# A change to a kernel

A Trainium2 kernel in Tile for eight cores. Each change is traced through the code before it is run; then its result is given, and at the end why.

## The inputs

From the reference program:

~~~python
kernel_name = 'mk_sandwich_d1_jaxref_r2_f2e052'
~~~

The reference program's inputs, by name, type and shape, before any split over the cores:

~~~text
L0_attn_x: bfloat16 [1, 8192, 512]
L0_attn_in_W: bfloat16 [512, 512]
L0_attn_in_b: bfloat16 [512]
L0_attn_log_dt: bfloat16 [512]
L0_attn_C: bfloat16 [512, 32, 2]
L0_attn_log_A_real: bfloat16 [512, 32]
L0_attn_A_imag: bfloat16 [512, 32]
L0_attn_D_skip: bfloat16 [512]
L0_attn_glu_W: bfloat16 [1024, 512]
L0_attn_glu_b: bfloat16 [1024]
L0_attn_out_W: bfloat16 [512, 512]
L0_attn_out_b: bfloat16 [512]
L0_ffn_gate_w1: bfloat16 [512, 512]
L0_ffn_gate_b1: bfloat16 [512]
L0_ffn_gate_w2: bfloat16 [8, 512]
L0_ffn_gate_b2: bfloat16 [8]
L0_ffn_W1: bfloat16 [2048, 512]
L0_ffn_b1: bfloat16 [2048]
L0_ffn_W2: bfloat16 [512, 2048]
L0_ffn_b2: bfloat16 [512]
L0_ffn_TW1: bfloat16 [8, 2048, 512]
L0_ffn_Tb1: bfloat16 [8, 2048]
L0_ffn_TW2: bfloat16 [8, 512, 2048]
L0_ffn_Tb2: bfloat16 [8, 512]
~~~

## The kernel

This version passes the check below. Parts that the changes do not touch are left out, as marked.

~~~python
import math
import concourse.bass as bass
from concourse import mybir
from concourse.libnrt import PhysicalAddress, get_dma_mask_from_physical, logical_to_physical_core_id
AF = mybir.ActivationFunctionType
ALU = mybir.AluOpType
AX = mybir.AxisListType
BF = mybir.dt.bfloat16
F32 = mybir.dt.float32
I32 = mybir.dt.int32
GROUPS = [list(range(8))]
CORES = ("core_a", "core_b", "hbm")
MAGIC = 12582912.0
TWO_PI = 6.283185
EPS = 1e-5
def input_shard_spec():
    return {
        "L0_attn_x": (None, CORES, None),
        "L0_attn_log_dt": (CORES,),
        "L0_attn_in_b": (CORES,),
        "L0_attn_C": (CORES, None, None),
        "L0_attn_log_A_real": (CORES, None),
# ... lines 23 to 29 left out
def kernel(tc, ins, outs):
    nc = tc.nc
    V, S, G, PE, SP = nc.vector, nc.scalar, nc.gpsimd, nc.tensor, nc.sync
    out = outs[0]
    I = {k.replace("L0_", ""): v for k, v in ins.items()}
    with (
        tc.sbuf_pool(name="persist", bufs=1) as pp,
        tc.psum_pool(name="psum", bufs=8) as ps,
        tc.tile_pool(name="dram", bufs=1, space=bass.MemoryType.DRAM) as dp,
    ):
        def bank(name, dt=F32):
            return ps.tile([128, 512] if dt == F32 else [128, 1024], dt, name=name, tag="bank")
        def rsqrt(y, v, t, V=V):
            V.tensor_scalar(t.bitcast(I32), v.bitcast(I32), 1, None, ALU.arith_shift_right)
            V.tensor_scalar(y.bitcast(I32), t.bitcast(I32), -1.0, float(0x5F3759DF), ALU.mult, ALU.add)
            for _ in range(2):
                V.scalar_tensor_tensor(t, y, -0.5, y, ALU.mult, ALU.mult)
                V.tensor_tensor(t, t, v, ALU.mult)
                V.scalar_tensor_tensor(y, t, 1.5, y, ALU.add, ALU.mult)
        def powh(y, v):
            G.tensor_tensor(y, v, mh[:, 0:1].to_broadcast(list(y.shape)), ALU.pow)
        def fill(n):
            fb_ = bank("fill")
            for _ in range(n):
                PE.matmul(fb_[:], idb[:], xt[:, 0], start=True, stop=True)
        mh = pp.tile([128, 1], F32, name="mh")
        G.memset(mh[:], -0.5)
        xt = pp.tile([128, 8, 512], BF, name="xt")
        xn = pp.tile([128, 8, 512], BF, name="xn")
        x1 = pp.tile([128, 8, 512], BF, name="x1")
        xn1T = pp.tile([128, 4, 1024], BF, name="xn1T")
        gluT = pp.tile([128, 4, 1024], BF, name="gluT")
        outT = pp.tile([128, 4, 512], BF, name="outT")
        gw1T = pp.tile([128, 4, 512], BF, name="gw1T")
        mv = pp.tile([128, 8, 2], F32, name="mv")
        idb = pp.tile([128, 128], BF, name="idb")
        rev = pp.tile([128, 128], BF, name="rev")
        nidb = pp.tile([128, 128], BF, name="nidb")
        sel = pp.tile([64, 2, 128], F32, name="sel")
        onesr = pp.tile([128, 128], BF, name="onesr")
        onesf = pp.tile([128, 128], F32, name="onesf")
        e0r = pp.tile([1, 128], BF, name="e0r")
        e0c = pp.tile([128, 1], F32, name="e0c")
        hsg = pp.tile([128, 4, 4], F32, name="hsg")
        gw2T = pp.tile([128, 4, 8], F32, name="gw2T")
        x_src = I["attn_x"][0].rearrange("(j p) f -> p j f", p=128)
        with tc.sbuf_pool(name="conv", bufs=1) as cp:
            T0 = cp.tile([128, 64, 128], BF, name="T0")
            F = cp.tile([128, 32, 128], BF, name="F")
            Pm = cp.tile([128, 32, 2, 3, 32], BF, name="Pm")
            Lm = cp.tile([128, 32, 128], BF, name="Lm")
            Qb = cp.tile([128, 32, 128], BF, name="Qb")
            rot = cp.tile([128, 2, 32, 64], BF, name="rot")
            Rt = cp.tile([128, 32, 64], F32, name="Rt")
            U = cp.tile([128, 8, 2, 4, 64], BF, name="U", tag="U")
            par = cp
            Cb = par.tile([64, 32, 2], BF, name="Cb")
            larb = par.tile([64, 32], BF, name="larb")
            aimb = par.tile([64, 32], BF, name="aimb")
            ldtb = par.tile([64, 1], BF, name="ldtb")
            Dsk = par.tile([1, 64], BF, name="Dsk")
            inb = par.tile([128, 64], BF, name="inb")
# ... lines 92 to 95 left out
            inN = par.tile([128, 4, 512], BF, name="inN", tag="nat", bufs=3)
# ... lines 97 to 101 left out
            ramp = par.tile([128, 128], BF, name="ramp")
            mask = par.tile([128, 32], BF, name="mask")
            G.iota(ramp[0:64], pattern=[[1, 128]], base=0, channel_multiplier=0, allow_small_or_imprecise_dtypes=True)
            G.memset(ramp[64:128], 1.0)
            G.memset(mask[:], 0.0)
# ... lines 107 to 110 left out
            for h in range(2):
                G.affine_select(sel[:, h].rearrange("c (k p) -> c k p", k=4), sel[:, h].rearrange("c (k p) -> c k p", k=4),
                                pattern=[[0, 4], [-2, 32]], compare_op=ALU.not_equal, fill=1.0, base=-h, channel_multiplier=1)
            G.memset(idb[:], 0.0)
            G.affine_select(idb[:], idb[:], pattern=[[-1, 128]], compare_op=ALU.not_equal, fill=1.0, base=0, channel_multiplier=1)
            G.memset(rev[:], 0.0)
            G.affine_select(rev[:], rev[:], pattern=[[1, 128]], compare_op=ALU.not_equal, fill=1.0, base=-127, channel_multiplier=1)
# ... lines 118 to 129 left out
            zer = par.tile([64, 128], BF, name="zer")
# ... lines 131 to 133 left out
            kpad = [dp.tile([16, 256], BF, name=f"kpad{q}") for q in range(4)]
            for q in range(4):
                SP.dma_start(out=kpad[q][:, 0:127], in_=zer[0:16, 0:127])
            def load_nat(rows):
                t = par.tile([128, 4, 512], BF, name="nat", tag="nat", bufs=3)
                SP.dma_start(out=t[:], in_=rows.rearrange("(c p) f -> p c f", p=128))
                return t
            nglu = [load_nat(I["attn_glu_W"][512 * hf:512 * hf + 512, :]) for hf in range(2)]
            nout = load_nat(I["attn_out_W"][:])
            gw2n = par.tile([8, 512], BF, name="gw2n")
            SP.dma_start(out=gw2n[:], in_=I["ffn_gate_w2"][:])
            vb = par.tile([12, 128], BF, name="vb")
            SP.dma_start(out=vb[0:8], in_=I["attn_glu_b"][:].rearrange("(c p) -> c p", p=128))
            SP.dma_start(out=vb[8:12], in_=I["ffn_gate_b1"][:].rearrange("(c p) -> c p", p=128))
            gb2 = pp.tile([128, 8], BF, name="gb2")
            SP.dma_start(out=gb2[:], in_=I["ffn_gate_b2"][:].partition_broadcast(128))
            ob = pp.tile([128, 512], BF, name="ob")
            SP.dma_start(out=ob[:], in_=I["attn_out_b"][:].partition_broadcast(128))
            bcol = pp.tile([128, 12], F32, name="bcol")
# ... lines 153 to 159 left out
            def sm(w=32, n=1):
                _c[0] += 1
                return chn.tile([64, n, w] if n > 1 else [64, w], F32, name=f"sm{_c[0]}")
            def tt(o, a, b, op):
                V.tensor_tensor(o, a, b, op)
# ... lines 165 to 168 left out
            XA = chn.tile([64, 2, 32], F32, name="XA")
            X = chn.tile([64, 5, 2, 32], F32, name="X")
            stats = lnp.tile([128, 8, 6], F32, name="stats")
            rs1 = lnp.tile([128, 3, 8], F32, name="rs1")
            rsx = pp.tile([128, 8], F32, name="rsx")
            inT = lnp.tile([128, 4, 512], BF, name="inT")
            def ln_stats(t):
                V.bn_stats(stats[:, t], xt[:, t])
                V.bn_aggr(mv[:, t], stats[:, t])
            def ln_scale(half):
                h4 = slice(4 * half, 4 * half + 4)
                V.tensor_scalar(rs1[:, 0, h4], mv[:, h4, 1], EPS, None, ALU.add)
                powh(rs1[:, 1, h4], rs1[:, 0, h4])
            side = []
            class Inter:
                def __getattr__(self, n):
                    fn = getattr(V, n)
                    def call(*args, **kw):
                        r = fn(*args, **kw)
                        if side:
                            side.pop(0)()
                        return r
                    return call
            W = Inter()
            def tc_(o, x, y, op):
                W.tensor_tensor(o, x, y, op)
            def later(fn, *args, **kw):
                side.append(lambda: fn(*args, **kw))
            class Later:
                def __getattr__(self, n):
                    return lambda *a_, **k_: later(getattr(V, n), *a_, **k_)
            L = Later()
            def later_stats(t):
                later(V.bn_stats, stats[:, t], xt[:, t])
                later(V.bn_aggr, mv[:, t], stats[:, t])
            def later_scale(half):
                h4 = slice(4 * half, 4 * half + 4)
                later(V.tensor_scalar, rs1[:, 0, h4], mv[:, h4, 1], EPS, None, ALU.add)
                rsqrt(rs1[:, 1, h4], rs1[:, 0, h4], rs1[:, 2, h4], V=L)
# ... lines 208 to 234 left out
            for h in range(2):
                PE.matmul(ra[:, 64 * h:64 * h + 64], sel[:, h], xa, start=True, stop=True)
            for h in range(2):
                PE.matmul(ra[64 * h:64 * h + 64, 128:160], xa, sel[:, h, 0:32], start=True, stop=True)
            isum = chn.tile([128, 2, 4], F32, name="isum")
            for c in range(4):
                ijk = lnp.tile([128, 512], BF, name="ijk", tag="ijk", bufs=2)
                S.activation(ijk[:], inN[:, c], AF.Copy, accum_out=isum[:, 0, c:c + 1])
            lhE = par.tile([64, 128], BF, name="lhE")
            ahi = par.tile([64, 128], BF, name="ahi")
            rr = par.tile([128, 32], F32, name="rr")
# ... lines 246 to 273 left out
            W.tensor_copy(Lc[:, 1], Xc[:, 1])
            def cmul(o, p, qr, qi, conj=False, eng=W):
                eng.tensor_tensor(T1[:], p[:], qr.unsqueeze(1).to_broadcast([64, 2, 32]), ALU.mult)
                eng.tensor_tensor(T2[:], p[:], qi.unsqueeze(1).to_broadcast([64, 2, 32]), ALU.mult)
                eng.tensor_tensor(o[:, 0], T1[:, 0], T2[:, 1], ALU.add if conj else ALU.subtract)
                if conj:
                    eng.tensor_tensor(o[:, 1], T1[:, 1], T2[:, 0], ALU.subtract)
                else:
                    eng.tensor_tensor(o[:, 1], T2[:, 0], T1[:, 1], ALU.add)
            N1, N2, Z = sm(32, 2), sm(32, 2), sm(32, 2)
            cmul(N1, Xc, Lc[:, 0], Lc[:, 1])
            cmul(N2, N1, Cf[:, 0], Cf[:, 1])
            uss = [lnp.tile([128, 8, 4, 64], BF, name="us", tag="us", bufs=2) for _ in range(2)]
            xTs = {}
            def x_flip(t0):
                pt = bank("pt", BF)
                for k, t in enumerate((t0, t0 + 1)):
                    for dc in range(4):
                        PE.transpose(pt[:, (k * 4 + dc) * 128:(k * 4 + dc + 1) * 128], xt[:, t, dc * 128:(dc + 1) * 128], rev[:])
                xTs[t0] = pt
            def x_evac(t0):
                xT = lnp.tile([128, 2, 4, 128], BF, name="xT", tag="xT", bufs=4)
                S.copy(xT[:].rearrange("p a b c -> p (a b c)"), xTs[t0][:])
                xTs[t0] = xT
            def in_proj(t):
                up = bank("up")
                for dc in range(4):
                    PE.matmul(up[:], xTs[t & ~1][:, t & 1, dc], inT[:, dc], start=dc == 0, stop=dc == 3)
                ups[t] = up
            ups = {}
            def in_scale(t):
                S.activation(uss[t // 4][:, :, t % 4, :], ups[t][:].rearrange("p (s c) -> p s c", s=8), AF.Copy, scale=rs1[:, 1, t:t + 1])
            def a2a_u(half):
                dst = U[:, :, half].rearrange("p r j h -> p r (j h)")
                with tc.collective(replica_groups=GROUPS, shared_outs=[U[:]], sems=1) as cc:
                    inc = cc.remote_dma_broadcast_einops(dst, uss[half][:].rearrange("p s j h -> p s (j h)"), remote_sem=cc.sems[0], rearrange="R p S f -> S p R f")
                    cc.wait_inc(cc.sems[0], inc, acquire=[U[:]])
            for half in range(2):
                pt = bank("pt", BF)
                for dd in range(2):
                    for oc in range(4):
                        dc = half * 2 + dd
                        PE.transpose(pt[:, (dd * 4 + oc) * 128:(dd * 4 + oc + 1) * 128], inN[:, oc, dc * 128:(dc + 1) * 128], idb[:])
                S.copy(inT[:, 2 * half:2 * half + 2].rearrange("p a b -> p (a b)"), pt[:])
            x_flip(0)
            x_evac(0)
# ... lines 320 to 322 left out
            def e_table(g):
                ep = bank("ep")
                PE.matmul(ep[:], lhE[:], Lm[0:64, 4 * g:4 * g + 4].rearrange("p a b -> p (a b)"), start=True, stop=True)
                S.activation(F[:, 4 * g:4 * g + 4].rearrange("p a b -> p (a b)"), ep[:], AF.Exp)
            lhs = par.tile([128, 3, 128], BF, name="lhs")
# ... lines 328 to 330 left out
            Gb = par.tile([128, 4, 8, 18], BF, name="Gb")
# ... lines 332 to 335 left out
            def permute_glu(hf):
                npt[hf] = par.tile([128, 4, 512], BF, name=f"np{hf}", tag="np_", bufs=2)
                for oc in range(4):
                    G.tensor_copy(npt[hf][:, oc].rearrange("p (q r k) -> p q r k", q=4, r=8),
                                  nglu[hf][:, oc].rearrange("p (r q k) -> p q r k", r=8, q=4))
# ... lines 341 to 350 left out
            warm = par.tile([1, 1], F32, name="warm")
            sc0 = par.tile([1, 1], F32, name="sc0")
            G.memset(sc0[:], 0.0)
            S.activation(warm[:], sc[0:1, 0, 0:1], AF.Sin)
            cmul(Z, N2, ar2[:], ai2[:], conj=True)
            m2, iz, it, ct = sm(), sm(), sm(), sm()
            tc_(T1[:], Z[:], Z[:], ALU.mult)
# ... lines 358 to 360 left out
            H, HR, HT, SG = sm(32, 3), sm(32, 3), sm(32, 3), sm()
# ... lines 362 to 373 left out
            def tap_weights():
                Dc, Gc, Dm2 = sm(32, 2), sm(32, 2), sm()
                L.tensor_tensor(H[:, 2], m2[:], iz[:], ALU.mult)
                rsqrt(HR[:, 2], H[:, 2], HT[:, 2], V=L)
                L.tensor_tensor(Dm2[:], H[:, 2], ena[:], ALU.mult)
                L.tensor_tensor(Dc[:], H[:, 0:2], Dm2[:].unsqueeze(1).to_broadcast([64, 2, 32]), ALU.mult)
                cmul(Gc, Dc, cosb[:], sinb[:], conj=True, eng=L)
                L.tensor_copy(X[:, 3], Gc[:])
                L.tensor_tensor(H[:, 2], H[:, 2], HR[:, 2], ALU.mult)
                L.tensor_copy(X[:, 4], dup(H[:, 2]))
# ... lines 384 to 391 left out
            def group(i):
                q, k = divmod(i, 4)
                if k < 2:
                    g = 2 * q + k
                    return lhs[:, 0], Lm[:, 4 * g:4 * g + 4].rearrange("p a b -> p (a b)")
                return lhs[:, k - 1], Lm[:, 8 * q:8 * q + 8, 0:64]
            def g_outer(i):
                l, rhs = group(i)
                bk[i] = bank("vp")
                PE.matmul(bk[i][:], l, rhs, start=True, stop=True, skip_group_check=True)
            def g_round(i):
                rb = par.tile([128, 512], BF, name="rb", tag="rb", bufs=3)
                V.tensor_scalar(rb[:], bk[i][:], MAGIC, MAGIC, ALU.add, ALU.subtract)
                PE.matmul(bk[i][:], nidb[:], rb[:], start=False, stop=True, skip_group_check=True)
            def g_sin(i):
                q, k = divmod(i, 4)
                if k < 2:
                    bk[i, "s"] = par.tile([128, 512], BF, name="sn", tag="sn", bufs=3)
                    dst = bk[i, "s"][:]
                else:
                    dst = rot[:, k - 2, 8 * q:8 * q + 8].rearrange("p a b -> p (a b)")
                S.activation(dst, bk[i][:], AF.Sin, scale=TWO_PI)
            def g_mul(i):
                q, k = divmod(i, 4)
                p8 = slice(8 * q, 8 * q + 8)
                if k < 2:
                    fg = F[:, 8 * q + 4 * k:8 * q + 4 * k + 4].rearrange("p a b -> p (a b)")
                    V.tensor_tensor(fg, fg, bk[i, "s"][:], ALU.mult)
                elif k == 3:
                    G.tensor_tensor(rot[:, :, p8], rot[:, :, p8], Dr[:, p8].unsqueeze(1).unsqueeze(3).to_broadcast([128, 2, 8, 64]), ALU.mult)
            tapbk = {}
            def tap_pe(q):
                kp = bank("kp")
                PE.matmul(kp[0:16, 0:128], Dsk[:, 16 * q:16 * q + 16], e0r[:], start=True, stop=False)
                gq = Gb[:, q].rearrange("p k x -> p (k x)")
                for k in range(8):
                    PE.matmul(kp[0:16, 0:128], gq[:, 16 * k:16 * k + 16], F[:, 8 * q + k], start=False, stop=k == 7)
                pt = bank("pt", BF)
                for k in range(8):
                    PE.transpose(pt[:, k * 128:(k + 1) * 128], F[:, 8 * q + k], idb[:])
                tapbk[q] = (pt, kp)
            def tap_out(q):
                kp = tapbk[q][1]
                kT = par.tile([16, 128], BF, name="kT", tag="kT", bufs=2)
                S.copy(kT[:], kp[0:16, 0:128])
                SP.dma_start(out=kpad[q][:, 127:255], in_=kT[:])
                p8 = slice(8 * q, 8 * q + 8)
# ... lines 439 to 445 left out
            def tap_act(q):
                pt, kp = tapbk[q]
                p8 = slice(8 * q, 8 * q + 8)
                src = pt[:].rearrange("p (a h c n) -> p (a h) c n", a=8, h=2, c=2)
                dst = Pm[:, p8].rearrange("p a h c n -> p (a h) c n")
                S.activation(dst[:, :, 0], src[:, :, 1], AF.Copy, scale=-1.0)
                S.copy(dst[:, :, 1], src[:, :, 0])
            def tap_dve(q):
                p8 = slice(8 * q, 8 * q + 8)
                dst = Pm[:, p8].rearrange("p a h c n -> p (a h) c n")
                (V if q in (0, 3) else G).tensor_copy(dst[:, :, 2], dst[:, :, 0])
            Dr = par.tile([128, 32], F32, name="Dr")
            def tap_spread():
                rg = bank("rg")
                for k in range(2):
                    for h in range(2):
                        PE.matmul(rg[64 * h:64 * h + 64, 32 * k:32 * k + 32], X[:, 3 + k].rearrange("p c n -> p (c n)"), sel[:, h, 0:32], start=True, stop=True)
                V.tensor_copy(Gb[0:64, :, :, 0], rg[0:64, 0:32].rearrange("p (q k) -> p q k", q=4))
                V.tensor_copy(Gb[64:128, :, :, 1], rg[64:128, 0:32].rearrange("p (q k) -> p q k", q=4))
                V.tensor_copy(Dr[:], rg[:, 32:64])
            def xs(k0, k1):
                return X[:, k0:k1].rearrange("p k c n -> p k (c n)")
            rp = bank("rp")
            for h in range(2):
                PE.matmul(rp[:, 0:384].rearrange("p (k h x) -> p h k x", k=3, h=2)[:, h], sel[:, h], xs(0, 3), start=True, stop=True)
            in_proj(2)
            hi = par.tile([128, 3, 128], BF, name="hi")
            S.copy(hi[:].rearrange("p k f -> p (k f)"), rp[:, 0:384])
            in_scale(1)
            x_evac(4)
# ... lines 476 to 520 left out
            yT = late.tile([128, 4, 1024], BF, name="yT")
            st = [dict() for _ in range(4)]
            ws = lambda n: late.tile([128, 512], BF, name=n, tag=n, bufs=4 if n[0] == "w" else 2)
            def ublk(h):
                return U[:, :, :, :, h].rearrange("p r a j -> p (r a j)")
            def rots(q):
                return (rot[:, k, 8 * q:8 * q + 8].rearrange("p a b -> p (a b)") for k in range(2))
            def u_bias(q, part=(slice(0, 2),)):
                for a_ in part:
                    uq = U[:, :, a_, :, 16 * q:16 * q + 16].rearrange("p r j h -> p r j h" if q == 0 else "p r a j h -> p (r a j) h")
                    G.tensor_tensor(uq, uq, inb[:, 16 * q:16 * q + 16].unsqueeze(1).to_broadcast([128, 64, 16]) if q else
                                    inb[:, 0:16].unsqueeze(1).unsqueeze(1).to_broadcast([128, 8, 4, 16]), ALU.add)
            def state_in(q):
                sp0, sp1 = bank("sp0"), bank("sp1")
                for k in range(8):
                    pr = 8 * q + k
                    for h2 in range(2):
                        o = slice(64 * h2, 64 * h2 + 64)
                        PE.matmul(sp0[o, 64 * k:64 * k + 64], Pm[:, pr, h2, 1:3].rearrange("p c n -> p (c n)"), ublk(2 * pr + h2), start=True, stop=True)
                        PE.matmul(sp1[o, 64 * k:64 * k + 64], Pm[:, pr, h2, 0:2].rearrange("p c n -> p (c n)"), ublk(2 * pr + h2), start=True, stop=True)
                st[q]["s"] = (sp0, sp1)
            def state_rot(q):
                sp0, sp1 = st[q]["s"]
                t1, t2 = ws("t1"), ws("t2")
                cq, sq = rots(q)
                V.tensor_tensor(t1[:], sp0[:], cq, ALU.mult)
                V.tensor_tensor(t2[:], sp1[:], sq, ALU.mult)
                st[q]["t"] = (t1, t2)
            def scan(q):
                (t1, t2), cq_sq = st[q]["t"], rots(q)
                cq, sq = cq_sq
                z, w1, w2 = ws("z"), ws("w1"), ws("w2")
                V.tensor_tensor(t1[:], t1[:], t2[:], ALU.add)
                V.tensor_tensor_scan(z[:], Rt[:, 8 * q:8 * q + 8].rearrange("p a b -> p (a b)"), t1[:], 0.0, ALU.mult, ALU.add)
                V.tensor_tensor(w1[:], z[:], cq, ALU.mult)
                V.tensor_tensor(w2[:], z[:], sq, ALU.mult)
                st[q]["w"] = (w1, w2)
            def near(q):
                yp = [bank("yp0"), bank("yp1")]
                for k in range(8):
                    for h2 in range(2):
                        h = 2 * (8 * q + k) + h2
                        PE.matmul(yp[h2][:, 64 * k:64 * k + 64], T0[:, h], ublk(h), start=k == 0, stop=False, skip_group_check=True)
                st[q]["y"] = yp
            def far(q):
                yp, (w1, w2) = st[q]["y"], st[q]["w"]
                for k in range(8):
                    pr = 8 * q + k
                    for h2 in range(2):
                        o = slice(64 * h2, 64 * h2 + 64)
                        PE.matmul(yp[h2][:, 64 * k + 1:64 * k + 64], F[o, pr], w1[o, 64 * k:64 * k + 63], start=False, stop=False, skip_group_check=True)
                        PE.matmul(yp[h2][:, 64 * k + 1:64 * k + 64], Qb[o, pr], w2[o, 64 * k:64 * k + 63], start=False, stop=True, skip_group_check=True)
                ys = late.tile([128, 8, 8, 16], BF, name="ys", tag="ys", bufs=2)
                for h2 in range(2):
                    dst = ys[:].rearrange("p s j (k h) -> p h k s j", h=2)[:, h2]
                    S.activation(dst, yp[h2][:].rearrange("p (k s j) -> p k s j", k=8, s=8), AF.Gelu)
                yr = late.tile([128, 8, 8, 16], BF, name="yr", tag="yr", bufs=2)
# ... lines 578 to 582 left out
            def collect(q):
                yl = late.tile([128, 8, 8, 16], BF, name="yl", tag="yl", bufs=2)
                for i, (j0, j1) in enumerate(((0, 4), (4, 8)) if q == 3 else ((0, 8),)):
                    pt = bank("pt", BF)
                    V.tensor_copy(yl[:, j0:j1], st[q]["r"][:].rearrange("p r j k -> p j r k")[:, j0:j1])
                    for j in range(j0, j1):
                        PE.transpose(pt[:, j * 128:(j + 1) * 128], yl[:, j].rearrange("p r k -> p (r k)"), idb[:])
                    src, dst = pt[:, 128 * j0:128 * j1], yT[:, q, 128 * j0:128 * j1]
                    last["yT"] = V.tensor_copy(dst, src) if q == 1 or i else S.copy(dst, src)
            def prep_glu(hf, q2_):
                pt = bank("pt", BF)
                for dq in range(2):
                    q = 2 * q2_ + dq
                    for oc in range(4):
                        PE.transpose(pt[:, (dq * 4 + oc) * 128:(dq * 4 + oc + 1) * 128], npt[hf][:, oc, 128 * q:128 * q + 128], idb[:])
                S.copy(gluT[:, 2 * q2_:2 * q2_ + 2, 512 * hf:512 * hf + 512], pt[:].rearrange("p (a b) -> p a b", a=2))
            def prep_out():
                osum = late.tile([128, 8], F32, name="osum")
                for half in range(2):
                    pt = bank("pt", BF)
                    for k in range(2):
                        for dblk in range(4):
                            oc = 2 * half + k
                            PE.transpose(pt[:, (k * 4 + dblk) * 128:(k * 4 + dblk + 1) * 128], nout[:, dblk, oc * 128:(oc + 1) * 128], idb[:])
                    for k in range(2):
                        oc = 2 * half + k
                        S.activation(outT[:, oc], pt[:, 512 * k:512 * k + 512], AF.Copy, accum_out=osum[:, oc:oc + 1])
                last["osum"] = osum
            def center_out():
                osum = last["osum"]
                V.tensor_scalar(osum[:, 4:8], osum[:, 0:4], 1.0 / 512, None, ALU.mult)
                for oc in range(4):
                    V.tensor_scalar(outT[:, oc], outT[:, oc], osum[:, 4 + oc:5 + oc], None, ALU.subtract)
            ngw = load_nat(I["ffn_gate_w1"][:])
            def prep_gate():
                for half in range(2):
                    pt = bank("pt", BF)
                    for k in range(2):
                        for oc in range(4):
                            dc = 2 * half + k
                            PE.transpose(pt[:, (k * 4 + oc) * 128:(k * 4 + oc + 1) * 128], ngw[:, oc, dc * 128:(dc + 1) * 128], idb[:])
                    last["gw", half] = pt
            def gate_evac():
                for half in range(2):
                    V.tensor_copy(gw1T[:, 2 * half:2 * half + 2].rearrange("p a b -> p (a b)"), last["gw", half][:])
            def prep_bias():
                pt = bank("pt", BF)
                for oc in range(4):
                    PE.transpose(pt[:, oc * 8:oc * 8 + 8], gw2n[:, oc * 128:(oc + 1) * 128], idb[0:8, 0:8])
                PE.transpose(pt[:, 32:44], vb[:], idb[0:12, 0:12])
                V.tensor_copy(gw2T[:].rearrange("p a b -> p (a b)"), pt[:, 0:32])
                V.tensor_copy(bcol[:], pt[:, 32:44])
# ... lines 635 to 657 left out
                        u_bias(q + 1)
                    tap_act(q)
                if 0 <= q - 1 < 4:
                    state_in(q - 1)
                if 0 <= q - 2 < 4:
                    scan(q - 2)
                if q == 0:
                    for k in range(4, 8):
                        g_outer(k)
                    for k in range(4, 6):
                        g_round(k)
                        g_sin(k)
                if q < 4:
                    tap_dve(q)
                if 0 <= q - 1 < 4:
                    state_rot(q - 1)
                if 0 < q < 3:
                    g_outer(i + 4)
                    g_outer(i + 5)
                    g_outer(i + 6)
                    g_outer(i + 7)
                if 0 < q < 4:
                    prep_glu((q - 1) // 2, (q - 1) % 2)
                if q == 5:
                    break
                if q >= 3:
                    near(q - 3)
                    far(q - 3)
            near(2)
            far(2)
            prep_out()
            near(3)
            far(3)
            prep_bias()
            S.activation(warm[:], sc0[:], AF.Sigmoid)
            collect(0)
            collect(1)
            center_out()
            prep_glu(1, 1)
            collect(2)
            prep_gate()
            fill(2)
            collect(3)
            gate_evac()
            vT = cp.tile([128, 4, 1024], BF, name="vT", tag="U")
            def glu(th_, oc):
                ts_ = slice(512 * th_, 512 * th_ + 512)
                zg, za = bank("zg"), bank("za")
                for q in range(4):
                    PE.matmul(zg[:], gluT[:, q, 512 + 128 * oc:640 + 128 * oc], yT[:, q, ts_], start=q == 0, stop=q == 3)
                for q in range(4):
                    PE.matmul(za[:], gluT[:, q, 128 * oc:128 * oc + 128], yT[:, q, ts_], start=q == 0, stop=q == 3)
                sg_ = late.tile([128, 512], BF, name="sg_", tag="z", bufs=2)
                S.activation(sg_[:], zg[:], AF.Sigmoid, bias=bcol[:, 4 + oc:5 + oc])
                V.scalar_tensor_tensor(vT[:, oc, ts_], za[:], bcol[:, oc:oc + 1], sg_[:], ALU.add, ALU.mult)
            ss = late.tile([128, 8, 8], F32, name="ss")
            zrow = pp.tile([128, 1], F32, name="zrow")
            V.memset(zrow[:], 0.0)
            rps = {}
            def out_mm(t0):
                for t in (t0, t0 + 1):
                    r = bank("r")
                    rps[t] = r
                    PE.matmul(r[:], idb[:], xn[:, t], start=True, stop=False)
                    for oc in range(4):
                        PE.matmul(r[:], vT[:, oc, 128 * t:128 * t + 128], outT[:, oc], start=False, stop=oc == 3)
                    jk = late.tile([128, 512], BF, name="jk", tag="t1", bufs=2)
                    S.activation(jk[:], r[:], AF.Square, accum_out=ss[:, 0, t:t + 1])
            def out_cov(t):
                jv = late.tile([128, 512], BF, name="jv", tag="t2", bufs=2)
                V.scalar_tensor_tensor(jv[:], rps[t][:], 2.0 / 512, xt[:, t], ALU.mult, ALU.mult, accum_out=ss[:, 1, t:t + 1])
            def cols(t0):
                return (ss[:, i, t0:t0 + 2] for i in range(8))
            def ln_a(t0):
                so, sx, vo, r1, tm, v2, r2, u = cols(t0)
                V.tensor_scalar(vo, so, 1.0 / 512, EPS, ALU.mult, ALU.add)
                powh(r1, vo)
            def ln_b(t0):
                so, sx, vo, r1, tm, v2, r2, u = cols(t0)
                V.scalar_tensor_tensor(u, so, 1.0 / 512, r1, ALU.mult, ALU.mult)
                V.tensor_tensor(u, u, sx, ALU.add)
                V.tensor_tensor(u, u, r1, ALU.mult)
                V.scalar_tensor_tensor(v2, u, EPS, mv[:, t0:t0 + 2, 1], ALU.add, ALU.add)
                V.tensor_scalar(v2, v2, EPS, None, ALU.max)
                powh(r2, v2)
            def ln_c(t0, part=(0, 1)):
                if 0 in part:
                    rps[-t0 - 1] = late.tile([128, 2, 512], BF, name="xq", tag="ys", bufs=2)
                xq = rps[-t0 - 1]
                for k in part:
                    t = t0 + k
                    V.scalar_tensor_tensor(x1[:, t], rps[t][:], ss[:, 3, t:t + 1], xt[:, t], ALU.mult, ALU.add)
                    V.tensor_scalar(xq[:, k], x1[:, t], mv[:, t, 0:1], ss[:, 6, t:t + 1], ALU.subtract, ALU.mult)
            def out_ln(t0):
                out_cov(t0)
                out_cov(t0 + 1)
                ln_a(t0)
                ln_b(t0)
                ln_c(t0)
            def flip(t0, apart=False):
                xq = rps[-t0 - 1]
                pt = bank("pt", BF)
                for k in range(2):
                    for dc in range(4):
                        PE.transpose(pt[:, dc * 256 + k * 128:dc * 256 + k * 128 + 128], xq[:, k, dc * 128:(dc + 1) * 128], idb[:])
                    if apart:
                        S.copy(xn1T[:, :, 128 * (t0 + k):128 * (t0 + k) + 128], pt[:].rearrange("p (a b) -> p a b", a=4)[:, :, 128 * k:128 * k + 128])
                if not apart:
                    S.copy(xn1T[:, :, 128 * t0:128 * t0 + 256], pt[:].rearrange("p (a b) -> p a b", a=4))
            def gate(t0, split=False):
                for oc in range(4):
                    hp = bank("hp")
                    for dc in range(4):
                        PE.matmul(hp[:, 0:256], gw1T[:, dc, 128 * oc:128 * oc + 128], xn1T[:, dc, 128 * t0:128 * t0 + 256], start=dc == 0, stop=dc == 3)
                    jk = late.tile([128, 512], BF, name="jk", tag="t1", bufs=2)
                    if split and oc % 2:
                        V.scalar_tensor_tensor(jk[:, 0:256], hp[:, 0:256], bcol[:, 8 + oc:9 + oc], zrow[:].to_broadcast([128, 256]), ALU.add, ALU.max,
                                               accum_out=hsg[:, oc, t0 // 2:t0 // 2 + 1])
                        continue
                    S.activation(jk[:, 0:256], hp[:, 0:256], AF.Relu, bias=bcol[:, 8 + oc:9 + oc], accum_out=hsg[:, oc, t0 // 2:t0 // 2 + 1])
            obs = late.tile([128, 2], F32, name="obs")
            V.tensor_reduce(obs[:, 0:1], ob[:], AX.X, ALU.add)
            V.tensor_scalar(obs[:, 1:2], obs[:, 0:1], 1.0 / 512, None, ALU.mult)
            V.tensor_scalar(ob[:], ob[:], obs[:, 1:2], None, ALU.subtract)
            for t in range(8):
                V.tensor_scalar(xn[:, t], xt[:, t], mv[:, t, 0:1], rsx[:, t:t + 1], ALU.subtract, ALU.mult)
                G.tensor_tensor(xn[:, t], xn[:, t], ob[:], ALU.add)
            gps = {}
            def gate_sum(gi):
                if gi == 0:
                    gps["gp"] = bank("gp")
                for oc in range(4):
                    PE.matmul(gps["gp"][:, 0:8], hsg[:, oc, gi:gi + 1].to_broadcast([128, 128]), gw2T[:, oc], start=gi + oc == 0, stop=gi + oc == 6,
                              skip_group_check=True)
            glu(0, 0)
            for oc in range(1, 4):
                glu(0, oc)
            glu(1, 0)
            out_mm(0)
            out_ln(0)
            out_mm(2)
            glu(1, 1)
            flip(0)
            out_ln(2)
            glu(1, 2)
            glu(1, 3)
            flip(2)
            out_mm(4)
            out_cov(4)
            out_cov(5)
            ln_a(4)
            out_mm(6)
            out_cov(6)
            ln_b(4)
            out_cov(7)
            ln_a(6)
            ln_c(4, (0,))
            ln_b(6)
            ln_c(4, (1,))
            gate(0)
            gate(2)
            flip(4)
            ln_c(6)
            gate(4)
            for gi in range(2):
                gate_sum(gi)
            flip(6, apart=True)
            gate_sum(2)
            gate(6, split=True)
            ms_cm.__exit__(None, None, None)
            late_cm.__exit__(None, None, None)
        with tc.sbuf_pool(name="ffn", bufs=1, reuse_waits="tile") as fp:
            def after(send):
                tc.add_manual_dep(send.ins, last["yT"].ins.name, mybir.DependencyInfo(mybir.DependencyClass.Sync, mybir.DependencyReason.DATA),
                                  reason="bulk weight loads follow the last activation exchange")
            tw1 = fp.tile([128, 9, 2, 512], BF, name="tw1", tag="tw1")
            tw2 = fp.tile([128, 9, 4, 256], BF, name="tw2", tag="tw2")
            after(SP.dma_start(out=tw1[:, 8], in_=I["ffn_W1"][:].rearrange("(k p) h -> p k h", p=128)))
            after(SP.dma_start(out=tw2[:, 8], in_=I["ffn_W2"][:].rearrange("(c p) f -> p c f", p=128)))
            after(SP.dma_start(out=tw1[:, 0:8].rearrange("p e k h -> p (e k) h"), in_=I["ffn_TW1"][:].rearrange("e (k p) h -> p (e k) h", p=128)))
            after(SP.dma_start(out=tw2[:, 0:8].rearrange("p e c f -> p (e c) f"), in_=I["ffn_TW2"][:].rearrange("e (c p) f -> p (e c) f", p=128)))
            tb1 = fp.tile([9, 2048], BF, name="tb1")
            tb2 = fp.tile([128, 512], BF, name="tb2")
            G.memset(tb2[:], 0.0)
            epsc = fp.tile([128, 1], F32, name="epsc")
            G.memset(epsc[:], EPS)
            SP.dma_start(out=tb1[0:8], in_=I["ffn_Tb1"][:])
            SP.dma_start(out=tb1[8:9], in_=I["ffn_b1"][:].unsqueeze(0))
            SP.dma_start(out=tb2[0:8], in_=I["ffn_Tb2"][:])
            SP.dma_start(out=tb2[8:9], in_=I["ffn_b2"][:].unsqueeze(0))
            ms2_cm = tc.manual_schedule(engines={mybir.EngineType.PE, mybir.EngineType.DVE})
            ms2_cm.__enter__()
            mps = {}
            def chunk(i, e, hc):
                return tw1[:, e, i, 128 * hc:128 * hc + 128] if i < 2 else tw2[:, e, hc, 128 * (i - 2):128 * (i - 2) + 128]
            def base_merge(i):
                mps[i] = bank("mp")
                for hc in range(4):
                    PE.matmul(mps[i][:, 128 * hc:128 * hc + 128], chunk(i, 8, hc), idb[:], start=hc == 0, stop=False, skip_group_check=True)
            def merge(i):
                for e in range(8):
                    for hc in range(4):
                        PE.matmul(mps[i][:, 128 * hc:128 * hc + 128], chunk(i, e, hc), gd[:, e], start=False, stop=e == 7, skip_group_check=True)
                return mps[i]
            base_merge(0)
            base_merge(1)
            gate_sum(3)
            gp = gps["gp"]
            base_merge(2)
            base_merge(3)
            fill(5)
            gs = fp.tile([128, 8], F32, name="gs")
            V.tensor_copy(gs[:], gp[:, 0:8])
            gr = fp.tile([128, 8, 8], F32, name="gr")
            with tc.collective(replica_groups=GROUPS, shared_outs=[gr[:]], sems=1) as cc:
                inc = cc.remote_dma_broadcast_einops(gr[:], gs[:], remote_sem=cc.sems[0], repeat="R p f -> S p R f")
                cc.wait_inc(cc.sems[0], inc, acquire=[gr[:]])
            gx = fp.tile([128, 9], F32, name="gx")
            V.tensor_reduce(gx[:, 0:8], gr[:].rearrange("p r e -> p e r"), AX.X, ALU.add)
            V.scalar_tensor_tensor(gx[:, 0:8], gx[:, 0:8], 1.0 / 8192, gb2[:], ALU.mult, ALU.add)
            V.memset(gx[:, 8:9], 1.0)
            gd = fp.tile([128, 8, 128], BF, name="gd")
            for e in range(8):
                V.tensor_scalar(gd[:, e], idb[:], gx[:, e:e + 1], None, ALU.mult)
            m1 = [fp.tile([128, 8, 4, 128], BF, name=f"m1_{k}", tag=f"m1_{k}") for k in range(2)]
            m2_ = [fp.tile([128, 8, 512], BF, name=f"m2_{k}") for k in range(2)]
            def gather(dst, src):
                with tc.collective(replica_groups=GROUPS, shared_outs=[dst], sems=1) as cc:
                    inc = cc.remote_dma_broadcast_einops(dst, src, remote_sem=cc.sems[0], repeat="R p f -> S p R f")
                    cc.wait_inc(cc.sems[0], inc, acquire=[dst])
            for k in range(2):
                mp = merge(k)
                ms = fp.tile([128, 512], BF, name="ms", tag="ms", bufs=4)
                V.tensor_copy(ms[:], mp[:])
                gather(m1[k][:].rearrange("p r a b -> p r (a b)"), ms[:])
            gtp = bank("gtp")
            PE.matmul(gtp[0:9, 0:1], gx[:], e0c[:], start=True, stop=True)
            gcol = fp.tile([9, 1], BF, name="gcol")
            grep = fp.tile([128, 128], BF, name="grep")
            G.memset(grep[:], 0.0)
            V.tensor_copy(gcol[:], gtp[0:9, 0:1])
            V.tensor_copy(grep[0:9], gtp[0:9, 0:1].to_broadcast([9, 128]))
            bp = bank("bp")
            for k in range(2):
                for R in range(8):
                    f0 = 256 * R + 128 * k
                    PE.matmul(bp[:, 8 * k + R:8 * k + R + 1], tb1[:, f0:f0 + 128], gcol[:], start=True, stop=True)
            mb1 = fp.tile([128, 16], F32, name="mb1")
            V.tensor_copy(mb1[:], bp[:, 0:16])
            msum = fp.tile([128, 4], F32, name="msum")
            for k in range(2):
                mp = merge(2 + k)
                mf = fp.tile([128, 512], F32, name="mf", tag="mf", bufs=2)
                S.activation(mf[:], mp[:], AF.Copy, accum_out=msum[:, k:k + 1])
                V.tensor_scalar(msum[:, 2 + k:3 + k], msum[:, k:k + 1], 1.0 / 512, None, ALU.mult)
                ms = fp.tile([128, 512], BF, name="ms", tag="ms", bufs=4)
                V.tensor_scalar(ms[:], mf[:], msum[:, 2 + k:3 + k], None, ALU.subtract)
                gather(m2_[k][:], ms[:])
            tbs = fp.tile([9, 2], F32, name="tbs")
            V.tensor_reduce(tbs[:, 0:1], tb2[0:9], AX.X, ALU.add)
            V.tensor_scalar(tbs[:, 1:2], tbs[:, 0:1], 1.0 / 512, None, ALU.mult)
            V.tensor_scalar(tb2[0:9], tb2[0:9], tbs[:, 1:2], None, ALU.subtract)
            uT = fp.tile([128, 16, 1024], BF, name="uT")
            for k in range(2):
                for R in range(8):
                    for th_ in range(2):
                        fps = bank("fps")
                        for hc in range(4):
                            PE.matmul(fps[:], m1[k][:, R, hc], xn1T[:, hc, 512 * th_:512 * th_ + 512], start=hc == 0, stop=hc == 3)
                        S.activation(uT[:, 8 * k + R, 512 * th_:512 * th_ + 512], fps[:], AF.Gelu_apprx_tanh, bias=mb1[:, 8 * k + R:8 * k + R + 1])
            bps = bank("bps")
            PE.matmul(bps[:], grep[:], tb2[:], start=True, stop=True)
            bb2 = fp.tile([128, 512], F32, name="bb2")
            V.tensor_copy(bb2[:], bps[:])
            fs = fp.tile([128, 4, 8], F32, name="fs")
            fo_t = []
            o_dst = out[0].rearrange("(r t p) f -> t p r f", r=8, p=128)
            for t in range(8):
                op_ = bank("op")
                if t == 7:
                    PE.matmul(op_[:], grep[:], tb2[:], start=True, stop=False)
                for c in range(16):
                    PE.matmul(op_[:], uT[:, c, 128 * t:128 * t + 128], m2_[c // 8][:, c % 8], start=c == 0 and t < 7, stop=c == 15)
                if t < 7:
                    ov = fp.tile([128, 512], F32, name="ov", tag="ov", bufs=2)
                    V.tensor_tensor(ov[:], op_[:], bb2[:], ALU.add)
                    op_ = ov
                jk = fp.tile([128, 512], BF, name="jk2", tag="jk2", bufs=2)
                S.activation(jk[:], op_[:], AF.Square, accum_out=fs[:, 0, t:t + 1])
                S.activation(fs[:, 2, t:t + 1], fs[:, 0, t:t + 1], AF.Sqrt, scale=1.0 / 512, bias=epsc[:, 0:1])
                V.reciprocal(fs[:, 1, t:t + 1], fs[:, 2, t:t + 1])
                fo = fp.tile([128, 512], BF, name=f"fo{t}")
                V.scalar_tensor_tensor(fo[:], op_[:], fs[:, 1, t:t + 1], x1[:, t], ALU.mult, ALU.add)
                fo_t.append(fo)
            ms2_cm.__exit__(None, None, None)
            fga = fp.tile([128, 9, 2, 512], BF, name="fga", tag="tw1")
            fgb = fp.tile([128, 9, 4, 256], BF, name="fgb", tag="tw2")
            fgc = [fp.tile([128, 8, 4, 128], BF, name=f"fgc{k}", tag=f"m1_{k}") for k in range(2)]
            fgd = fp.tile([128, 2, 8, 512], BF, name="fgd")
            va = fga[:].rearrange("p a b c -> p (a b) c")
            vb_ = fgb[:].rearrange("p a (b c) d -> p (a b) (c d)", c=2)
            fg = [fgd[:, 0], fgd[:, 1], va[:, 0:8], va[:, 8:16], vb_[:, 0:8], vb_[:, 8:16],
                  fgc[0][:].rearrange("p a b c -> p a (b c)"), fgc[1][:].rearrange("p a b c -> p a (b c)")]
            ENG = [mybir.EngineType.Pool, mybir.EngineType.SP]
            with tc.collective(replica_groups=GROUPS, shared_outs=[fga[:], fgb[:], fgc[0][:], fgc[1][:], fgd[:]], sems=8) as cc:
                for arm in tc.SwitchCoreId(ENG, n=256):
                    me, node = arm.pa, arm.node_id_4
                    base = arm.logical - arm.logical % 8
                    phys = [logical_to_physical_core_id(base + r, node) for r in range(8)]
                    to = PhysicalAddress.from_phys(phys[0], node_id=node)
                    rank = arm.logical % 8
                    for t in range(8):
                        cc.remote_dma(fg[t][:, rank], fo_t[t][:], remote_sem=cc.sems[t], pid=to.pnc, routing_id=to.rid,
                                      dma_engine_mask=get_dma_mask_from_physical(phys[rank], phys[0]))
                    if rank == 0:
                        total = sum(get_dma_mask_from_physical(p, phys[0]).bit_count() for p in phys)
                        for t in range(8):
                            cc.wait_inc(cc.sems[t], total, acquire=[fg[t]])
                            SP.dma_start(out=o_dst[t], in_=fg[t])
~~~

## The check

Each version is built for the chip and then run in the instruction-level simulator with its race detector on. The run must end, and the outputs must be finite and agree with the reference within bounds. A version can fail by a data race, a semaphore race, a deadlock, NaN or inf, wrong values, a read of memory that it has not written, or a refusal by the build. The simulator fills memory that was never written with NaN and refuses most reads of bytes that still belong to an earlier tile. Tile gives a tile its slot at its first write; tiles of one tag take their slots in the order in which the code first writes them, while other ready work may be reordered; a deadlock over slots is found when the kernel is built.

## Change 1, to the kernel above

~~~diff
--- before.py
+++ after.py
@@ -754,18 +754,17 @@
                 ln_a(t0)
                 ln_b(t0)
                 ln_c(t0)
-            def flip(t0, apart=False):
+            def flip(t0, part=None):
                 xq = rps[-t0 - 1]
                 pt = bank("pt", BF)
-                for k in range(2):
+                ks = (0, 1) if part is None else (part,)
+                for k in ks:
                     for dc in range(4):
                         PE.transpose(pt[:, dc * 256 + k * 128:dc * 256 + k * 128 + 128], xq[:, k, dc * 128:(dc + 1) * 128], idb[:])
-                    if apart:
-                        S.copy(xn1T[:, :, 128 * (t0 + k):128 * (t0 + k) + 128], pt[:].rearrange("p (a b) -> p a b", a=4)[:, :, 128 * k:128 * k + 128])
-                if not apart:
-                    S.copy(xn1T[:, :, 128 * t0:128 * t0 + 256], pt[:].rearrange("p (a b) -> p a b", a=4))
-            def gate(t0, split=False):
-                for oc in range(4):
+                w0, w1 = 128 * ks[0], 128 * ks[-1] + 128
+                S.copy(xn1T[:, :, 128 * t0 + w0:128 * t0 + w1], pt[:].rearrange("p (a b) -> p a b", a=4)[:, :, w0:w1])
+            def gate(t0, split=False, ocs=range(4)):
+                for oc in ocs:
                     hp = bank("hp")
                     for dc in range(4):
                         PE.matmul(hp[:, 0:256], gw1T[:, dc, 128 * oc:128 * oc + 128], xn1T[:, dc, 128 * t0:128 * t0 + 256], start=dc == 0, stop=dc == 3)
@@ -818,12 +817,14 @@
             gate(2)
             flip(4)
             ln_c(6)
-            gate(4)
-            for gi in range(2):
-                gate_sum(gi)
-            flip(6, apart=True)
+            flip(6, 0)
+            gate(4, True, (0, 1))
+            flip(6, 1)
+            gate(4, True, (2, 3))
+            gate_sum(0)
+            gate(6, True)
+            gate_sum(1)
             gate_sum(2)
-            gate(6, split=True)
             ms_cm.__exit__(None, None, None)
             late_cm.__exit__(None, None, None)
         with tc.sbuf_pool(name="ffn", bufs=1, reuse_waits="tile") as fp:
@@ -864,7 +865,6 @@
             gate_sum(3)
             gp = gps["gp"]
             base_merge(2)
-            base_merge(3)
             fill(5)
             gs = fp.tile([128, 8], F32, name="gs")
             V.tensor_copy(gs[:], gp[:, 0:8])
@@ -905,14 +905,23 @@
             mb1 = fp.tile([128, 16], F32, name="mb1")
             V.tensor_copy(mb1[:], bp[:, 0:16])
             msum = fp.tile([128, 4], F32, name="msum")
-            for k in range(2):
-                mp = merge(2 + k)
+            def center_w2(k, mp):
                 mf = fp.tile([128, 512], F32, name="mf", tag="mf", bufs=2)
                 S.activation(mf[:], mp[:], AF.Copy, accum_out=msum[:, k:k + 1])
                 V.tensor_scalar(msum[:, 2 + k:3 + k], msum[:, k:k + 1], 1.0 / 512, None, ALU.mult)
                 ms = fp.tile([128, 512], BF, name="ms", tag="ms", bufs=4)
                 V.tensor_scalar(ms[:], mf[:], msum[:, 2 + k:3 + k], None, ALU.subtract)
                 gather(m2_[k][:], ms[:])
+            center_w2(0, merge(2))
+            acc = fp.tile([128, 4, 128], F32, name="acc")
+            accb = fp.tile([128, 4, 128], BF, name="accb")
+            for e in range(8):
+                V.scalar_tensor_tensor(accb[:] if e == 7 else acc[:], tw2[:, e, :, 128:256], gx[:, e:e + 1], acc[:] if e else tw2[:, 8, :, 128:256], ALU.mult, ALU.add)
+            def flip_w2():
+                mp = bank("mp")
+                for hc in range(4):
+                    PE.matmul(mp[:, 128 * hc:128 * hc + 128], accb[:, hc], idb[:], start=hc == 0, stop=hc == 3, skip_group_check=True)
+                center_w2(1, mp)
             tbs = fp.tile([9, 2], F32, name="tbs")
             V.tensor_reduce(tbs[:, 0:1], tb2[0:9], AX.X, ALU.add)
             V.tensor_scalar(tbs[:, 1:2], tbs[:, 0:1], 1.0 / 512, None, ALU.mult)
@@ -925,6 +934,8 @@
                         for hc in range(4):
                             PE.matmul(fps[:], m1[k][:, R, hc], xn1T[:, hc, 512 * th_:512 * th_ + 512], start=hc == 0, stop=hc == 3)
                         S.activation(uT[:, 8 * k + R, 512 * th_:512 * th_ + 512], fps[:], AF.Gelu_apprx_tanh, bias=mb1[:, 8 * k + R:8 * k + R + 1])
+                    if (k, R) == (0, 6):
+                        flip_w2()
             bps = bank("bps")
             PE.matmul(bps[:], grep[:], tb2[:], start=True, stop=True)
             bb2 = fp.tile([128, 512], F32, name="bb2")
~~~

### Trace

**1. The diff, hunk by hunk.**
- `flip`: `apart` becomes `part`; `ks` selects which transposes run and `w0:w1` selects the copied columns. Touches a `pt` bank and `xn1T`.
- `gate`: gains `ocs`. Touches `hp` banks, `jk` (tag `t1`, 2 slots), `hsg`.
- Tail: `flip(6, 0)`, `gate(4, True, (0, 1))`, `flip(6, 1)`, `gate(4, True, (2, 3))`, `gate_sum(0)`, `gate(6, True)`, `gate_sum(1)`, `gate_sum(2)`.
- `base_merge(3)` is removed.
- `center_w2(k, mp)` is a function, called for `merge(2)`; `acc` (F32) and `accb` (BF) are new tiles; eight vector instructions merge W2's second half; `flip_w2` uses one new `mp` bank.
- `flip_w2()` runs once, after `(k, R) == (0, 6)` of the `fps` loop.

**2. `flip` by hand.** With `part=None`, `ks=(0,1)`, `w0=0`, `w1=256`: the copy is the old full one for `t0` 0, 2, 4. For `flip(6, 0)`, transposes write columns `dc*256 + 0..127`; the copy takes `[:, :, 0:128]` into `xn1T` 768:896. For `flip(6, 1)`, a fresh bank gets `dc*256 + 128..255`; the copy takes 128:256 into 896:1024. Does either copy read the half of its bank that was not written? No: `w0, w1 = 128 * ks[0], 128 * ks[-1] + 128` equals the written half. `xq` for `t0=6` is stored at `rps[-7]` by `ln_c(6)`, which stands before both calls.

**3. `gate` coverage.** `gate(4)` runs oc 0,1 and later 2,3, so `hsg[:, 0..3, 2]` is filled; `gate(6, True)` fills column 3. Its matmuls read `xn1T` 768:1024, both halves written by the two flips. Odd oc goes to the vector engine with `hp` as the only PSUM tensor; `bcol` and `zrow` are in SBUF, and `zrow` is cleared before the loops. The accumulated output adds up `max(hp+b, 0)`, the same sum that the ReLU path produces.

**4. Can the new order lock slots?** The PE order is flip(6,0), two `hp`, flip(6,1), two `hp`, `gp`, four `hp`. The vector order is `ln_c(6)`, gate(4) oc 1 and 3, gate(6) oc 1 and 3. `ln_c(6)` needs a `ys` slot, freed by `flip(2)`'s transposes, already earlier on PE; it also frees banks `r` 6 and 7. Each `hp` frees on its single reader, and those readers wait only on earlier PE work or an earlier `jk`. `jk` has no reader, so its slot frees when its writer ends. Only `gp` stays held. No cycle appears.

**5. `gate_sum`.** The calls are still 0, 1, 2, 3. `start=gi + oc == 0` is true once; gi=3, oc=3 gives the stop. Every term addresses `gp[:, 0:8]`, so the bits set by the first matmul make the rest add. Work in between goes to other banks, because `gp` remains live until `V.tensor_copy(gs[:], gp[:, 0:8])`. Column 2 of `hsg` is written before `gate_sum(2)`, column 3 before `gate_sum(3)`.

**6. Removal of `base_merge(3)`.** Is `mps[3]` still read? `merge` is called with 0, 1 and then 2 only. The held banks fall by one, and no wait depended on the removed matmuls.

**7. The vector merge.** e=0: `acc = tw2[:,0,:,128:256]*gx[:,0] + tw2[:,8,:,128:256]`. e=4: `acc = tw2[:,4]*gx[:,4] + acc`. e=7: `accb = tw2[:,7]*gx[:,7] + acc`. All operands are [128, 4, 128]; the scalar is [128, 1] F32. In place use has identical input and output patterns. Both tensor inputs start at partition 0, so the quadrant hazard that the Trainium skill describes for two SBUF inputs does not arise. `gx` and the `tw2` loads are tracked tiles written earlier. No reduction into BF occurs; only the final elementwise result is rounded.

**8. Is it the same quantity?** The old `merge(3)` used `chunk(3, e, hc) = tw2[:, e, hc, 128:256]` against a diagonal of gates, giving the transpose scaled per contraction row. `flip_w2` takes `accb[:, hc]` against `idb`: `accb.T`, with the scaling already applied per partition. Layout `mp[:, 128*hc ...]` is identical. One BF rounding is added before centring, one is lost from the BF gates in `gd`; a relative size near 2^-9 on weights stored as BF anyway.

**9. PSUM flags in `flip_w2`.** hc=0 has `start=True`, clearing the bits of the entire 2 KiB bank; hc 1, 2, 3 lack it. The Trainium skill's PSUM page says a matmul without the first flag overwrites where the bit is clear, so columns 128..511 are overwritten, and column block 0 keeps its data. Blocks 0 to 2 never see `stop`; is that harmful? The same page says the last flag has no observable effect, and `far` already leaves columns `64*k` without a stop before the Gelu reads them.

**10. Placement of `flip_w2`.** PE order: fps for R 0..6 of k=0 (14 banks rotating), four matmuls, R=7, then k=1. `accb` precedes in vector order and depends on no later PE work: `center_w2(0)`'s vector instructions wait for `merge(2)` through `mf`, which is ahead. The two new vector instructions in `center_w2(1)` stand ahead of `bb2`'s copy, and that copy waits only for a later PE matmul. `mp` frees at the `mf` activation. `ms` is the fourth of 4 slots, `mf` the second of 2. `gather(m2_[1])` comes after `gather(m2_[0])` on all cores alike, and its sends need nothing from the layer output loop. `m2_[1]` is first read at c=8 of that loop.

**11. Space.** Printed persistent tiles, rounded to 32 bytes: 53,472. In `ffn`: weights 36,864; `tb1`/`tb2` 5,120; small tiles 928; `gd` 2,048; `m1` and `m2_` 32,768; `ms` 4,096; `mf` 4,096; `uT` 32,768; `bb2` 2,048; `ov` 4,096; `jk2` 2,048; `fo` 8,192; `fgd` 16,384: 151,456. `acc` 2,048 and `accb` 1,024 bring it to 154,528. The sum is 208,000 against about 208 KiB on the Trainium skill's SBUF page, so about 4,800 remain on printed tiles. Left-out lines might hold further persistent tiles; that stays unknown.

**12. Late reuse.** `fgb` takes `tw2`'s slot. Its new readers, the eight vector instructions, are recorded accesses of `tw2`, so the release waits for them; `fo` also depends on them through `m2_[1]`.

**13. Weighing.** No fault has emerged. The riskiest new access is the four-block write of `flip_w2` into one bank, closed by `start=hc == 0` as the only clear; the next is the 3 KiB of growth, which fits by the printed sum. The forecast is that the version will pass.

Verdict before the run: it passes the check (chance of passing: 86 in 100).

### Result

The version passed the check.

## Why change 1 passed

A near version read memory that it had not written, or went out of bounds:

~~~text
concourse.bass_interp.WorkerFailure: Worker process crashed during simulation: 1 (exit code 1), 2 (exit code 1), 3 (exit code 1), 4 (exit code 1), 5 (exit code 1), 6 (exit code 1), 7 (exit code 1), 8 (exit code 1)
Worker 1 raised RuntimeError: Attempt to read data for sbuf tensor m2_1_1942 (id: 246) accessed memory that's potentially conflicting with
- Rt_131 (line 83, id: 31)
- vT_1444 (line 702, id: 186)
(The other workers' errors are in this exception's `raised`, and on stderr.)
~~~

From that version to this one:

~~~diff
--- before.py
+++ after.py
@@ -882,5 +882,4 @@
             m1 = [fp.tile([128, 8, 4, 128], BF, name=f"m1_{k}", tag=f"m1_{k}") for k in range(2)]
             m2_ = [fp.tile([128, 8, 512], BF, name=f"m2_{k}") for k in range(2)]
-            G.memset(m2_[1][:, 0, 0:2], 0.0)
             def gather(dst, src):
                 with tc.collective(replica_groups=GROUPS, shared_outs=[dst], sems=1) as cc:
@@ -915,6 +914,6 @@
                 gather(m2_[k][:], ms[:])
             center_w2(0, merge(2))
-            acc = fp.tile([128, 4, 128], F32, name="acc", tag="mf", bufs=2)
-            accb = fp.tile([128, 4, 128], BF, name="accb", tag="ms", bufs=4)
+            acc = fp.tile([128, 4, 128], F32, name="acc")
+            accb = fp.tile([128, 4, 128], BF, name="accb")
             for e in range(8):
                 V.scalar_tensor_tensor(accb[:] if e == 7 else acc[:], tw2[:, e, :, 128:256], gx[:, e:e + 1], acc[:] if e else tw2[:, 8, :, 128:256], ALU.mult, ALU.add)
@@ -936,6 +935,6 @@
                             PE.matmul(fps[:], m1[k][:, R, hc], xn1T[:, hc, 512 * th_:512 * th_ + 512], start=hc == 0, stop=hc == 3)
                         S.activation(uT[:, 8 * k + R, 512 * th_:512 * th_ + 512], fps[:], AF.Gelu_apprx_tanh, bias=mb1[:, 8 * k + R:8 * k + R + 1])
-                if (k, R) == (0, 6):
-                    flip_w2()
+                    if (k, R) == (0, 6):
+                        flip_w2()
             bps = bank("bps")
             PE.matmul(bps[:], grep[:], tb2[:], start=True, stop=True)
~~~

The new path for the second half of W2 stands on `flip_w2()` being reached: since `base_merge(3)` and `merge(3)` are gone, `center_w2(1, mp)` inside it is the only call that fills `m2_[1]`. Here `if (k, R) == (0, 6):` stands inside `for R in range(8)`, beside `for th_ in range(2)`, so it is true once, after the seventh R of k=0. `gather(m2_[1][:]...)` then announces its count with `acquire=[dst]`, and the output matmuls that read `m2_[c // 8]` from c=8 wait for it.

In the near version the test stood one level out, after the R loop. R is 7 there on both trips, so the pairs are (0, 7) and (1, 7), and `flip_w2()` never ran. Only `G.memset(m2_[1][:, 0, 0:2], 0.0)` wrote the tile, 2 of its 4,096 columns. The message reports a read of `m2_1_1942` over bytes of `Rt_131` and `vT_1444`, tiles of the closed `conv` pool; the reader is likely the c=8 matmul. The rule comes from the check and the message: most reads of bytes that still belong to an earlier tile are refused.

The different tags of `acc` and `accb` do not explain that message.

The trace in hindsight. The forecast was right. Step 10 decided it: it runs the loop as R 0..6, four matmuls, R=7, and places the gather before c=8. It treats this as a matter of order and slots, and step 13 ranks `start=hc == 0` as the riskiest access instead of the reached call that alone fills `m2_[1]`.

Step 10 is false in "14 banks rotating": seven R values by two `th_` give 14 `fps` tiles, over the 8 slots of tag `bank`. Its `ms` (4 of 4) and `mf` (2 of 2) counts hold.

Step 11 recounts to 53,472 + 154,528 = 208,000, leaving about 4,800; the result settles its doubt about left-out persistent tiles. The pass also settles the slot question of step 4 and the rounding of step 8 for the checker; chip behaviour was not run.

To carry over. When a change moves a tile's only full write into a helper called under a loop test, evaluate that test at its exact indentation with the values the loop variables hold there, and confirm that the call runs before the tile's first read.
